# A change to a kernel

A Trainium2 kernel in raw Bass. Each change is traced through the code before it is run; then its result is given, and at the end why.

## The inputs

From the reference program:

~~~python
kernel_name = 'mk_adj_resnorm_d2_adj_r2_402dfb'
_drawn_inputs = setup_inputs
def setup_inputs(seed: int=0):
    np.random.seed(seed)
    _w = jnp.asarray
    def _rec_inputs():
        import jax
        import jax.numpy as jnp
        _gk = jax.random.key(seed)
        x = -0.0005207 + 1.001 * jax.random.normal(jax.random.fold_in(_gk, 1), (8192, 128), jnp.float32)
        _a = jax.random.bernoulli(jax.random.fold_in(_gk, 2), 0.000976562, (8192, 8192))
        _a = jnp.logical_or(_a, jnp.swapaxes(_a, -1, -2))
        _a = jnp.logical_or(_a, jnp.eye(8192, dtype=bool))
        _af = _a.astype(jnp.float32)
        _af = _af * jax.random.uniform(jax.random.fold_in(_gk, 3), (8192, 8192), jnp.float32, 0.05, 1)
        adj = _af
        return (x, adj)
    x, adj = _rec_inputs()
    def _L0_gnn_setup():
        import jax, jax.numpy as jnp
        import numpy as np
        N = 8192
        F_IN = 128
        F_OUT = 128
        key = jax.random.key(seed)
        k1, k2, k3, k4 = jax.random.split(key, 4)
        x = jax.random.normal(k1, (N, F_IN), dtype=jnp.float32)
        adj = jax.random.uniform(k2, (N, N), dtype=jnp.float32)
        bound = 1.0 / np.sqrt(2 * F_IN)
        W = jax.random.uniform(k3, (F_OUT, 2 * F_IN), minval=-bound, maxval=bound, dtype=jnp.float32)
        b = jax.random.uniform(k4, (F_OUT,), minval=-bound, maxval=bound, dtype=jnp.float32)
        return {'x': x, 'adj': adj, 'W': W, 'b': b}
    _L0_gnn_all = _L0_gnn_setup()
    _L0_gnn_in = {k: v for k, v in _L0_gnn_all.items() if k in ('W', 'b')}
    del _L0_gnn_all
    def _L1_gnn_setup():
        import jax, jax.numpy as jnp
        import numpy as np
        N = 4096
        IN_DIM = 128
        OUT_DIM = 128
        EDGE_P = 0.002
        key = jax.random.key(seed)
        k1, k2, k3, k4 = jax.random.split(key, 4)
        H = jax.random.normal(k1, (N, IN_DIM), dtype=jnp.float32)
        A = (jax.random.uniform(k2, (N, N)) < EDGE_P).astype(jnp.float32)
        limit = np.sqrt(6.0 / (IN_DIM + OUT_DIM)).astype(np.float32)
        W = jax.random.uniform(k3, (OUT_DIM, IN_DIM), minval=-limit, maxval=limit, dtype=jnp.float32)
        bound = 1.0 / np.sqrt(IN_DIM)
        b = jax.random.uniform(k4, (OUT_DIM,), minval=-bound, maxval=bound, dtype=jnp.float32)
        return {'H': H, 'A': A, 'W': W, 'b': b}
    _L1_gnn_all = _L1_gnn_setup()
    _L1_gnn_in = {k: v for k, v in _L1_gnn_all.items() if k in ('W', 'b')}
    del _L1_gnn_all
    return {'x': x, 'adj': adj, 'L0_gnn_W': _L0_gnn_in['W'], 'L0_gnn_b': _L0_gnn_in['b'], 'L1_gnn_W': _L1_gnn_in['W'], 'L1_gnn_b': _L1_gnn_in['b']}
def setup_inputs(seed=0):
    import zlib
    import numpy as np
    out = dict(_drawn_inputs(seed))
    spreads = {}
    factors = {}
    for name, (base, spread) in spreads.items():
        noise = np.random.default_rng([zlib.crc32(name.encode()), seed]).standard_normal(out[name].shape)
        drawn = base * np.exp(spread * noise) if base else spread * noise
        out[name] = jnp.asarray(drawn.astype(out[name].dtype))
    for name, factor in factors.items():
        out[name] = (out[name] * factor).astype(out[name].dtype)
    return out
~~~

## The kernel

This version passes the check below.

~~~python
import concourse.bass as bass
from concourse import mybir
from contextlib import ExitStack
P = 128
F = 128
MB = 512
KC = MB // P
NB = 16
SB = 4
TILE = KC * MB
RAW = 4
STAGED = 4
AHEAD = 3
LAST = F - 1
EPS = 1e-5
TINY = 1.2e-38
def row_steps(row):
    s, r = divmod(row, SB)
    fresh = [("F", row, j) for j in range(SB * s, NB)]
    double = [("D", row, j) for j in range(SB * s)]
    late = [("L", SB * u + r, SB * (s - 1) + v) for u in range(s) for v in range(SB)]
    mixed = fresh[:8]
    for n, step in enumerate(double):
        mixed += [step, late[n]] + fresh[8 + n:9 + n]
    return mixed + fresh[8 + len(double):]
def last_steps():
    c = NB - SB
    head = [(0, c), (0, c + 1), (0, c + 2), (1, c), (1, c + 1), (1, c + 2), (2, c), (0, c + 3), (2, c + 1),
            (1, c + 3), (2, c + 2), (2, c + 3)]
    return [("X", *at) for at in head + [(i, j) for i in range(3, NB) for j in range(c, NB)]]
STEPS = [step for row in range(NB) for step in row_steps(row)] + last_steps()
COUNT = len(STEPS)
END0 = [max(t for t, (kind, i, _) in enumerate(STEPS) if i == row and kind in "FD") for row in range(NB)]
OWN = {row: max(t for t, (kind, i, _) in enumerate(STEPS) if i == row and kind == "D") for row in range(SB, NB)}
END1 = [max(t for t, (kind, i, _) in enumerate(STEPS) if i == row and kind == "X") for row in range(NB)]
LATE = [t for t, (kind, _, _) in enumerate(STEPS) if kind == "L"]
GROUPS = [LATE[n:n + SB] for n in range(0, len(LATE), SB)]
SCALE = [7] * (NB - 1) + [6]
DIAGONAL = [t for t, (kind, i, j) in enumerate(STEPS) if kind in "LX" and i == j]
def two_layers(nc, tiles, x_t, w0_t, w1_t, b0, b1, eye, out):
    fp32, fp32r = mybir.dt.float32, mybir.dt.float32r
    ALU, ACT = mybir.AluOpType, mybir.ActivationFunctionType
    x1_spill = nc.dram_tensor("x1_spill", (NB, P, MB), fp32, kind="Internal").ap()
    low_spill = nc.dram_tensor("low_spill", (NB, P, MB), fp32, kind="Internal").ap()
    out_v = out.rearrange("(i c p) f -> i p c f", c=KC, p=P)
    def ended0(t):
        return [row for row in range(NB) if END0[row] == t]
    def scaled(t):
        return [row for row in range(NB) if END0[row] + SCALE[row] == t]
    def owned(t):
        return [row for row in OWN if OWN[row] == t]
    def ended1(t):
        return [row for row in range(NB) if END1[row] == t]
    def grouped(t):
        return [n for n in range(len(GROUPS)) if GROUPS[n][-1] == t]
    ctx = ExitStack()
    with ctx:
        def sb(name, shape, dt=fp32):
            return ctx.enter_context(nc.sbuf_tensor(name, shape, dt))
        def pb(name):
            return ctx.enter_context(nc.psum_tensor(name, [P, MB], fp32))
        def sem(name):
            return ctx.enter_context(nc.semaphore(name))
        def chunked(t):
            return t.rearrange("p (c f) -> p c f", c=KC)
        z_hi = sb("z_hi", [P, NB, KC, F], fp32r)
        z_lo = sb("z_lo", [P, NB, KC, F], fp32r)
        g_hi = sb("g_hi", [P, NB, KC, F], fp32r)
        g_lo = sb("g_lo", [P, NB, KC, F], fp32r)
        a_hi = sb("a_hi", [P, 2, KC, MB], fp32r)
        a_lo = sb("a_lo", [P, 2, KC, MB], fp32r)
        raw = sb("raw", [P, RAW * TILE + MB])
        acc_t = sb("acc_t", [P, MB])
        wide = sb("wide", [P, MB])
        h = sb("h", [P, MB])
        x1 = sb("x1", [P, MB])
        low_own = sb("low_own", [P, MB])
        low_late = raw[:, RAW * TILE:RAW * TILE + MB]
        wn_t = sb("wn_t", [P, F])
        ws_t = sb("ws_t", [P, F])
        w1c = sb("w1c", [P, F])
        ident = sb("ident", [P, P])
        not_last = sb("not_last", [P, 1])
        b0_col = sb("b0_col", [P, 1])
        b0_last = sb("b0_last", [P, 1])
        eps = sb("eps", [P, KC])
        minus_one = sb("minus_one", [P, KC])
        minus_half = sb("minus_half", [P, 2 * KC])
        stats = sb("stats", [P, KC, 6])
        mean_var = sb("mean_var", [P, KC, 2])
        deg_pos = sb("deg_pos", [P, KC])
        pow_in = sb("pow_in", [P, 2 * KC])
        pow_out = sb("pow_out", [P, 2 * KC])
        g_scale = sb("g_scale", [P, KC])
        dinv = sb("dinv", [P, NB * KC])
        mean_var2 = sb("mean_var2", [P, 3, KC, 2])
        pow_in2 = sb("pow_in2", [P, KC])
        rstd2 = sb("rstd2", [P, 3, KC])
        shift2 = sb("shift2", [P, 3, KC])
        h_v, x1_v, g_raw = chunked(h[:, :]), chunked(x1[:, :]), chunked(wide[:, :])
        averager, w1_raw, b1_row = (low_own[:, n * F:(n + 1) * F] for n in range(3))
        staged = [h[:, :], x1[:, :], low_own[:, :], low_late]
        x1_back = z_hi[:, :, :, :].bitcast(fp32)
        low_back = z_lo[:, :, :, :].bitcast(fp32).rearrange("p j c f -> p j (c f)")
        sum_t = [acc_t, wide]
        relu_v = chunked(low_late)
        h2 = [chunked(t[:, :]) for t in (h, x1, low_own)]
        acc0, acc1, own, ps_tr, late0, late1 = (pb(n) for n in ("acc0", "acc1", "own", "ps_tr", "late0", "late1"))
        acc = [acc0, acc1]
        late = [late0, late1]
        ps_z = [chunked(t[:, :]) for t in (late0, late1, ps_tr, own)]
        last_sum = [acc0, own, acc1]
        ps_out = [chunked(t[:, :]) for t in late]
        tr_v = chunked(ps_tr[:, :])
        s_wnld, s_wn = sem("wn_loaded"), sem("wn_shifted")
        s_const, s_fill = sem("const_loaded"), sem("constants_filled")
        s_w, s_w1fill, s_w1ld, s_mean, s_w1 = (sem(n) for n in ("ws_ready", "w1_room_filled", "w1_loaded",
                                                                "w1_mean_in_psum", "w1_centred"))
        s_xs = [sem(f"x_staged{n}") for n in range(STAGED)]
        s_zp, s_zh, s_z = sem("z_in_psum"), sem("z_hi_ready"), sem("z_ready")
        s_raw = [sem(f"raw_loaded{n}") for n in range(RAW)]
        s_diag = sem("one_added")
        s_hi, s_lo = sem("a_hi_ready"), sem("a_lo_ready")
        s_hifree, s_lofree = sem("a_hi_multiplied"), sem("a_lo_multiplied")
        s_xt, s_row, s_oa = sem("x_t_loaded"), sem("layer0_row_done"), sem("acc_t_ready")
        s_tr, s_h, s_stat = sem("h_in_psum"), sem("h_ready"), sem("stats_ready")
        s_rstd, s_gr, s_gh, s_g = sem("powers_ready"), sem("g_raw_ready"), sem("g_hi_ready"), sem("g_ready")
        s_x1, s_x1st = sem("x1_ready"), sem("x1_stored")
        s_own, s_ownst = sem("own_low_copied"), sem("own_low_stored")
        s_sum, s_latest = sem("late_low_copied"), sem("late_low_stored")
        s_x1back, s_x1last = sem("x1_back"), sem("last_x1_moved")
        s_lowback, s_lowlast = sem("low_back"), sem("last_low_back")
        s_lowfull = [sem(f"full_low{u}_back") for u in range(NB // SB - 1)]
        s_acc, s_pj, s_relu = sem("row_sum_ready"), sem("row_projected"), sem("relu_ready")
        s_res, s_stat2, s_rstd2 = sem("residual_added"), sem("last_stats_ready"), sem("last_powers_ready")
        s_y = sem("y_ready")
        s_yst = [sem(f"y_stored{n}") for n in range(3)]
        s_ylast = sem("last_y_stored")
        s_dve, s_pool = sem("dve_step"), sem("pool_step")
        block = ctx.enter_context(nc.Block())
        @block.sync
        def _(sp):
            def load_x(j):
                if j >= STAGED:
                    sp.wait_ge(s_zp, j - STAGED + 1)
                sp.dma_start(staged[j % STAGED], x_t[:, j * MB:(j + 1) * MB]).then_inc(s_xs[j % STAGED], 16)
            sp.dma_start(wn_t[:, :], w0_t[F:2 * F, :]).then_inc(s_wnld, 16)
            load_x(0)
            for t, (_, row, col) in enumerate(STEPS):
                if t >= RAW:
                    sp.wait_ge(s_lo, t - RAW + 1)
                n = t % RAW
                sp.dma_start(raw[:, n * TILE:(n + 1) * TILE], tiles[row * NB + col, :, :]).then_inc(s_raw[n], 16)
                if t == 0:
                    load_x(1)
                    load_x(2)
                elif t + 2 < NB:
                    load_x(t + 2)
            sp.wait_ge(s_y, NB)
            n = (NB - 1) % 3
            sp.dma_start(out_v[NB - 1, :, :, :], h2[n]).then_inc(s_ylast, 16)
            for n in range(3):
                sp.wait_ge(s_yst[n], 16 * len(range(n, NB - 1, 3)))
            sp.wait_ge(s_ylast, 16)
        @block.scalar
        def _(act):
            def round_z(j):
                act.wait_ge(s_zp, j + 1)
                nc.scalar.activation(z_hi[:, j, :, 0:LAST], ps_z[j % len(ps_z)][:, :, 0:LAST], ACT.Copy
                                     ).then_inc(s_zh, 1)
            def round_tile(t):
                n = t % RAW
                act.wait_ge(s_raw[n], 16 * (t // RAW + 1))
                if t in DIAGONAL:
                    act.wait_ge(s_diag, DIAGONAL.index(t) + 1)
                if t >= 2:
                    act.wait_ge(s_hifree, t - 1)
                    act.wait_ge(s_lo, t - 1)
                nc.scalar.activation(a_hi[:, t % 2, :, :],
                                     raw[:, n * TILE:(n + 1) * TILE].rearrange("p (c m) -> p c m", c=KC),
                                     ACT.Copy).then_inc(s_hi, 1)
            def copy_row(row):
                act.wait_ge(s_row, row + 1)
                nc.scalar.activation(acc_t[:, :], acc[row % 2][:, :], ACT.Identity, bias=b0_col[:, 0:1]
                                     ).then_inc(s_oa, 1)
            def copy_own(row):
                act.wait_ge(s_lofree, OWN[row] + 1)
                if row == SB:
                    act.wait_ge(s_w1, 1)
                else:
                    act.wait_ge(s_ownst, 16 * (row - SB))
                nc.scalar.activation(low_own[:, :], own[:, :], ACT.Copy).then_inc(s_own, 1)
            def fetch_h(row):
                act.wait_ge(s_tr, row + 1)
                if row > 0:
                    act.wait_ge(s_x1, row)
                nc.scalar.activation(h_v[:, :, 0:LAST], tr_v[:, :, 0:LAST], ACT.Copy).then_inc(s_h, 1)
            def round_g(row):
                act.wait_ge(s_gr, row + 1)
                nc.scalar.activation(g_hi[:, row, :, :], g_raw, ACT.Copy).then_inc(s_gh, 1)
            def relu(row):
                act.wait_ge(s_pj, row + 1)
                if row == 0:
                    act.wait_ge(s_latest, 16 * len(GROUPS))
                else:
                    act.wait_ge(s_res, row)
                for c in range(KC):
                    k = row * KC + c
                    done = nc.scalar.activation(relu_v[:, c, :], ps_out[row % 2][:, c, :], ACT.Relu,
                                                scale=dinv[:, k:k + 1])
                done.then_inc(s_relu, 1)
            def finish(row):
                act.wait_ge(s_rstd2, row + 1)
                n = row % 3
                for c in range(KC):
                    done = nc.scalar.activation(h2[n][:, c, :], h2[n][:, c, :], ACT.Identity,
                                                bias=shift2[:, n, c:c + 1], scale=rstd2[:, n, c:c + 1])
                done.then_inc(s_y, 1)
            for j in range(AHEAD):
                round_z(j)
            for t in range(COUNT + 9):
                if t < COUNT:
                    round_tile(t)
                if 2 <= t and t + 1 < NB:
                    round_z(t + 1)
                for row in ended0(t - 2):
                    copy_row(row)
                for row in owned(t - 2):
                    copy_own(row)
                for row in ended0(t - 3):
                    fetch_h(row)
                for row in ended1(t - 3):
                    relu(row)
                for row in scaled(t - 1):
                    round_g(row)
                for row in ended1(t - 8):
                    finish(row)
        @block.vector
        def _(dve):
            def step_done(op, n):
                op.then_inc(s_dve, 1)
                dve.wait_ge(s_dve, n)
            dve.wait_ge(s_wnld, 16)
            nc.vector.tensor_scalar(wn_t[:, 0:LAST], wn_t[:, 0:LAST], wn_t[:, LAST:F], None, ALU.subtract
                                    ).then_inc(s_wn, 1)
            nc.vector.memset(z_hi[:, :, :, LAST:F].bitcast(fp32), 1.0)
            nc.vector.memset(z_lo[:, :, :, LAST:F].bitcast(fp32), 0.0)
            nc.vector.memset(eps[:, :], EPS)
            nc.vector.memset(minus_one[:, :], -1.0)
            nc.vector.memset(minus_half[:, :], -0.5).then_inc(s_fill, 1)
            def rest_of_z(j):
                dve.wait_ge(s_zh, j + 1)
                nc.vector.tensor_tensor(z_lo[:, j, :, 0:LAST], ps_z[j % len(ps_z)][:, :, 0:LAST],
                                        z_hi[:, j, :, 0:LAST].bitcast(fp32), ALU.subtract).then_inc(s_z, 1)
            def prepare_self():
                dve.wait_ge(s_const, 4 * 16)
                nc.vector.tensor_scalar(ws_t[:, 0:LAST], ws_t[:, 0:LAST], ws_t[:, LAST:F], None, ALU.subtract)
                nc.vector.tensor_scalar(not_last[:, :], ident[:, LAST:P], -1.0, 1.0, ALU.mult, ALU.add)
                step_done(nc.vector.tensor_scalar(b0_col[:, :], b0_col[:, :], b0_last[:, 0:1], None, ALU.subtract), 1)
                nc.vector.tensor_tensor(b0_col[:, :], b0_col[:, :], ident[:, LAST:P], ALU.add)
                step_done(nc.vector.memset(ws_t[:, LAST:F], 0.0), 2)
                step_done(nc.vector.tensor_tensor(ws_t[:, 0:LAST], ws_t[:, 0:LAST], ident[:, 0:LAST], ALU.add), 3)
                nc.vector.tensor_scalar(ws_t[:, 0:LAST], ws_t[:, 0:LAST], ident[:, LAST:P], None, ALU.subtract
                                        ).then_inc(s_w, 1)
            def room_for_w1():
                nc.vector.memset(h_v[:, :, LAST:F], 0.0)
                nc.vector.memset(averager, 1.0 / F)
                nc.vector.memset(b1_row, 0.0).then_inc(s_w1fill, 1)
            START = 4
            def centre_w1():
                dve.wait_ge(s_mean, 1)
                step_done(nc.vector.tensor_tensor(w1c[:, :], w1_raw, own[:, 0:F], ALU.subtract), START + 1)
                nc.vector.scalar_tensor_tensor(w1c[:, :], w1c[:, :], not_last[:, 0:1], b1_row, ALU.mult, ALU.add
                                               ).then_inc(s_w1, 1)
            def add_one(t):
                n = t % RAW
                dve.wait_ge(s_raw[n], 16 * (t // RAW + 1))
                across = raw[:, n * TILE:n * TILE + KC * (MB + P)].rearrange("p (c m) -> p c m", c=KC)[:, :, 0:P]
                nc.vector.tensor_tensor(across, across, ident[:, :].unsqueeze(1).to_broadcast([P, KC, P]), ALU.add
                                        ).then_inc(s_diag, 1)
            def rest_of_tile(t):
                dve.wait_ge(s_hi, t + 1)
                if t >= 2:
                    dve.wait_ge(s_lofree, t - 1)
                n = t % RAW
                nc.vector.tensor_tensor(a_lo[:, t % 2, :, :],
                                        raw[:, n * TILE:(n + 1) * TILE].rearrange("p (c m) -> p c m", c=KC),
                                        a_hi[:, t % 2, :, :].bitcast(fp32), ALU.subtract).then_inc(s_lo, 1)
            def statistics(from_h, into, step, signal):
                for c in range(KC):
                    done = nc.vector.bn_stats(stats[:, c, :], from_h[:, c, :])
                step_done(done, step)
                for c in range(KC):
                    done = nc.vector.bn_aggr(into[:, c, :], stats[:, c, :])
                done.then_inc(signal, 1)
            def measure(row):
                dve.wait_ge(s_h, row + 1)
                dve.wait_ge(s_w1fill, 1)
                if row > 0:
                    dve.wait_ge(s_rstd, row)
                nc.vector.tensor_scalar(deg_pos[:, :], tr_v[:, :, LAST], 0.0, None, ALU.is_gt)
                nc.vector.tensor_scalar(pow_in[:, KC:2 * KC], tr_v[:, :, LAST], TINY, None, ALU.max)
                statistics(h_v, mean_var, START + row + (row > 0), s_stat)
            def scale_g(row):
                dve.wait_ge(s_rstd, row + 1)
                nc.vector.tensor_tensor(g_raw[:, :, 0:LAST], h_v[:, :, 0:LAST],
                                        g_scale[:, :].unsqueeze(2).to_broadcast([P, KC, LAST]), ALU.mult
                                        ).then_inc(s_gr, 1)
            def rest_of_g(row):
                dve.wait_ge(s_gh, row + 1)
                nc.vector.tensor_tensor(g_lo[:, row, :, :], g_raw, g_hi[:, row, :, :].bitcast(fp32), ALU.subtract
                                        ).then_inc(s_g, 1)
            def normalise(row):
                if row > 0:
                    dve.wait_ge(s_x1st, 16 * row)
                for c in range(KC):
                    done = nc.vector.tensor_scalar(x1_v[:, c, :], h_v[:, c, :], mean_var[:, c, 0:1],
                                                   pow_out[:, c:c + 1], ALU.subtract, ALU.mult)
                done.then_inc(s_x1, 1)
            def copy_late(n):
                dve.wait_ge(s_lofree, GROUPS[n][-1] + 1)
                if n > 0:
                    dve.wait_ge(s_latest, 16 * n)
                nc.vector.tensor_copy(low_late, late[n % 2][:, :]).then_inc(s_sum, 1)
            def add_low(row):
                dve.wait_ge(s_lofree, END1[row] + 1)
                if row == 0:
                    dve.wait_ge(s_lowback, 16 * (NB - NB // SB))
                elif row == NB - 1:
                    dve.wait_ge(s_lowlast, 16)
                elif row % SB == SB - 1:
                    dve.wait_ge(s_lowfull[row // SB], 16)
                if row >= 2:
                    dve.wait_ge(s_pj, row - 1)
                nc.vector.tensor_tensor(sum_t[row % 2][:, :], last_sum[row % 3][:, :], low_back[:, row, :], ALU.add
                                        ).then_inc(s_acc, 1)
            def residual(row):
                dve.wait_ge(s_relu, row + 1)
                if row >= 3:
                    dve.wait_ge(s_yst[row % 3], 16 * (row // 3))
                elif row == 2:
                    dve.wait_ge(s_ownst, 16 * (NB - SB))
                elif row == 1:
                    dve.wait_ge(s_x1last, 16)
                else:
                    dve.wait_ge(s_x1back, 16 * (NB - 1))
                nc.vector.tensor_tensor(h2[row % 3], relu_v, x1_back[:, row, :, :], ALU.add).then_inc(s_res, 1)
            def measure_last(row):
                dve.wait_ge(s_res, row + 1)
                statistics(h2[row % 3], mean_var2[:, row % 3, :, :], START + NB + row + 1, s_stat2)
            for j in range(AHEAD):
                rest_of_z(j)
            for t in range(COUNT + 5):
                if t < COUNT:
                    rest_of_tile(t)
                if t + 2 in DIAGONAL:
                    add_one(t + 2)
                if 2 <= t and t + 1 < NB:
                    rest_of_z(t + 1)
                if t == 6:
                    prepare_self()
                if t == NB + 1:
                    room_for_w1()
                if t == NB + 8:
                    centre_w1()
                for row in ended1(t - 1):
                    add_low(row)
                for n in grouped(t - 2):
                    copy_late(n)
                for row in ended0(t - 3):
                    measure(row)
                for row in ended1(t - 3):
                    residual(row)
                for row in ended1(t - 4):
                    measure_last(row)
                for row in scaled(t):
                    scale_g(row)
                for row in scaled(t - 1):
                    rest_of_g(row)
                for row in scaled(t - 2):
                    normalise(row)
        @block.gpsimd
        def _(pool):
            pool.wait_ge(s_zp, 3)
            pool.dma_start(ws_t[:, :], w0_t[0:F, :]).then_inc(s_const, 16)
            pool.dma_start(ident[:, :], eye).then_inc(s_const, 16)
            pool.dma_start(b0_col[:, :], b0).then_inc(s_const, 16)
            pool.dma_start(b0_last[:, :], b0[LAST:F, :].to_broadcast([P, 1])).then_inc(s_const, 16)
            pool.dma_start(wide[:, :], x_t[:, 0:MB]).then_inc(s_xt, 16)
            pool.wait_ge(s_fill, 1)
            def load_w1():
                pool.wait_ge(s_w1fill, 1)
                pool.dma_start(w1_raw, w1_t).then_inc(s_w1ld, 16)
                pool.dma_start(b1_row[LAST:F, :], b1).then_inc(s_w1ld, 16)
            def powers(row):
                pool.wait_ge(s_stat, row + 1)
                nc.gpsimd.tensor_tensor(pow_in[:, 0:KC], mean_var[:, :, 1], eps[:, :], ALU.add).then_inc(s_pool, 1)
                pool.wait_ge(s_pool, 3 * row + 1)
                nc.gpsimd.tensor_tensor(pow_out[:, :], pow_in[:, :], minus_half[:, :], ALU.pow).then_inc(s_pool, 1)
                pool.wait_ge(s_pool, 3 * row + 2)
                at = dinv[:, row * KC:(row + 1) * KC]
                nc.gpsimd.tensor_tensor(at, pow_out[:, KC:2 * KC], deg_pos[:, :], ALU.mult).then_inc(s_pool, 1)
                pool.wait_ge(s_pool, 3 * row + 3)
                nc.gpsimd.tensor_copy(g_raw[:, :, LAST], at)
                nc.gpsimd.tensor_tensor(g_scale[:, :], pow_out[:, 0:KC], at, ALU.mult).then_inc(s_rstd, 1)
            def store_own(row):
                pool.wait_ge(s_own, row - SB + 1)
                pool.dma_start(low_spill[row, :, :], low_own[:, :]).then_inc(s_ownst, 16)
            def store_x1(row):
                pool.wait_ge(s_x1, row + 1)
                pool.dma_start(x1_spill[row, :, :], x1[:, :]).then_inc(s_x1st, 16)
            def load_xt(row):
                pool.wait_ge(s_g, row)
                pool.dma_start(wide[:, :], x_t[:, row * MB:(row + 1) * MB]).then_inc(s_xt, 16)
            def store_late(n):
                row = STEPS[GROUPS[n][0]][1]
                pool.wait_ge(s_sum, n + 1)
                if n < SB:
                    pool.dma_start(low_spill[row, :, :], low_late).then_inc(s_latest, 16)
                else:
                    pool.wait_ge(s_latest, 16 * n)
                    if row >= SB:
                        pool.wait_ge(s_ownst, 16 * (row - SB + 1))
                    pool.dma_start(low_spill[row, :, :], low_late, accum_op=ALU.add).then_inc(s_latest, 16)
            def x1_back_in(t, col):
                pool.wait_ge(s_lofree, t + 1)
                pool.wait_ge(s_x1st, 16 * (col + 1))
                pool.dma_start(x1_back[:, col, :, :].rearrange("p c f -> p (c f)"), x1_spill[col, :, :]
                               ).then_inc(s_x1back, 16)
            def low_back_in(t, col, groups, signal):
                pool.wait_ge(s_lofree, t + 1)
                pool.wait_ge(s_latest, 16 * groups)
                if col >= SB:
                    pool.wait_ge(s_ownst, 16 * (col - SB + 1))
                pool.dma_start(low_back[:, col, :], low_spill[col, :, :]).then_inc(signal, 16)
            def move_last_x1():
                pool.wait_ge(s_x1, NB)
                pool.dma_start(x1_back[:, NB - 1, :, :].rearrange("p c f -> p (c f)"), x1[:, :]
                               ).then_inc(s_x1last, 16)
            def powers_last(row):
                n = row % 3
                pool.wait_ge(s_stat2, row + 1)
                nc.gpsimd.tensor_tensor(pow_in2[:, :], mean_var2[:, n, :, 1], eps[:, :], ALU.add)
                nc.gpsimd.tensor_tensor(shift2[:, n, :], mean_var2[:, n, :, 0], minus_one[:, :], ALU.mult
                                        ).then_inc(s_pool, 1)
                pool.wait_ge(s_pool, 3 * NB + 2 * row + 1)
                nc.gpsimd.tensor_tensor(rstd2[:, n, :], pow_in2[:, :], minus_half[:, 0:KC], ALU.pow
                                        ).then_inc(s_pool, 1)
                pool.wait_ge(s_pool, 3 * NB + 2 * row + 2)
                nc.gpsimd.tensor_tensor(shift2[:, n, :], shift2[:, n, :], rstd2[:, n, :], ALU.mult
                                        ).then_inc(s_rstd2, 1)
            def store_y(row):
                pool.wait_ge(s_y, row + 1)
                pool.dma_start(out_v[row, :, :, :], h2[row % 3]).then_inc(s_yst[row % 3], 16)
            held = [(t, col) for t, (kind, row, col) in enumerate(STEPS) if row == NB - 1 and kind in "FD"]
            held_by = {col: t for t, col in held}
            full = {SB * u + SB - 1: len(GROUPS) - NB // SB + 2 + u for u in range(NB // SB - 1)}
            for t in range(COUNT + 9):
                if t == NB + 1:
                    load_w1()
                for row in owned(t - 2):
                    store_own(row)
                for n in grouped(t - 2):
                    store_late(n)
                for row in ended0(t - 3):
                    powers(row)
                for row in scaled(t - 2):
                    store_x1(row)
                    if row + 1 < NB:
                        load_xt(row + 1)
                    else:
                        move_last_x1()
                for at, col in held:
                    if t == max(at + 2, END0[NB - 2] + 9) and col < NB - 1:
                        x1_back_in(at, col)
                        if col not in full:
                            low_back_in(at, col, len(GROUPS) - NB // SB + 1, s_lowback)
                for col in full:
                    if t == GROUPS[full[col] - 1][-1] + 5:
                        low_back_in(held_by[col], col, full[col], s_lowfull[col // SB])
                if t == END0[NB - 1] + 4:
                    low_back_in(END0[NB - 1], NB - 1, len(GROUPS), s_lowlast)
                for row in ended1(t - 4):
                    powers_last(row)
                for row in ended1(t - 8):
                    if row < NB - 1:
                        store_y(row)
        @block.tensor
        def _(pe):
            pe.wait_ge(s_wn, 1)
            def project_x(j):
                pe.wait_ge(s_xs[j % STAGED], 16 * (j // STAGED + 1))
                if j >= len(ps_z):
                    pe.wait_ge(s_z, j - len(ps_z) + 1)
                for c in range(KC):
                    done = nc.tensor.matmul(ps_z[j % len(ps_z)][:, c, :], staged[j % STAGED][:, c * P:(c + 1) * P],
                                            wn_t[:, :], start=True, stop=True)
                done.then_inc(s_zp, 1)
            def high(bank, t, hi, lo, first):
                for c in range(KC):
                    for part in (lo, hi):
                        done = nc.tensor.matmul(bank[:, :], part[:, c, :], a_hi[:, t % 2, c, :],
                                                start=first and c == 0 and part is lo, stop=False)
                return done
            def low(bank, t, hi, final):
                for c in range(KC):
                    done = nc.tensor.matmul(bank[:, :], hi[:, c, :], a_lo[:, t % 2, c, :], start=False,
                                            stop=final and c == KC - 1)
                return done
            def add_x(row):
                if row == 0:
                    pe.wait_ge(s_w, 1)
                pe.wait_ge(s_xt, 16 * (row + 1))
                nc.tensor.matmul(acc[row % 2][:, :], ws_t[:, :], wide[:, :], start=False, stop=True
                                 ).then_inc(s_row, 1)
            def turn_row(row):
                pe.wait_ge(s_oa, row + 1)
                if row > 0:
                    pe.wait_ge(s_stat, row)
                for c in range(KC):
                    done = nc.tensor.transpose(ps_tr[:, c * P:(c + 1) * P], acc_t[:, c * P:(c + 1) * P], ident[:, :])
                done.then_inc(s_tr, 1)
            def mean_of_w1():
                pe.wait_ge(s_w1ld, 2 * 16)
                nc.tensor.matmul(own[:, 0:F], averager, w1_raw, start=True, stop=True).then_inc(s_mean, 1)
            def project_row(row):
                pe.wait_ge(s_acc, row + 1)
                if row < 2:
                    pe.wait_ge(s_sum, len(GROUPS))
                else:
                    pe.wait_ge(s_relu, row - 1)
                for c in range(KC):
                    done = nc.tensor.matmul(ps_out[row % 2][:, c, :], sum_t[row % 2][:, c * P:(c + 1) * P], w1c[:, :],
                                            start=True, stop=True)
                done.then_inc(s_pj, 1)
            def layer0_tile(t, row, col, double):
                if t in (0, END0[row - 1] + 1, END0[row - 1] + 2) and row >= 2:
                    pe.wait_ge(s_oa, row - 1)
                if row == 0:
                    pe.wait_ge(s_z, col + 1)
                pe.wait_ge(s_hi, t + 1)
                z = z_hi[:, col, :, :], z_lo[:, col, :, :]
                g = g_hi[:, col, :, :], g_lo[:, col, :, :]
                opens = STEPS[t - 1][1] != row and STEPS[t][2] == SB * (row // SB)
                done = high(acc[row % 2], t, *z, opens or t == 0)
                if double:
                    if col == 0:
                        if row == SB:
                            pe.wait_ge(s_w1, 1)
                        else:
                            pe.wait_ge(s_own, row - SB)
                    if row % SB == 0:
                        pe.wait_ge(s_g, col + 1)
                    done = high(own, t, *g, col == 0)
                done.then_inc(s_hifree, 1)
                pe.wait_ge(s_lo, t + 1)
                done = low(acc[row % 2], t, z[0], False)
                if double:
                    done = low(own, t, g[0], t == OWN[row])
                done.then_inc(s_lofree, 1)
                if t == END0[row]:
                    add_x(row)
            def late_tile(t, col):
                n, v = divmod(LATE.index(t), SB)
                if v == 0 and n >= 2:
                    pe.wait_ge(s_sum, n - 1)
                pe.wait_ge(s_g, col + 1)
                pe.wait_ge(s_hi, t + 1)
                high(late[n % 2], t, g_hi[:, col, :, :], g_lo[:, col, :, :], v == 0).then_inc(s_hifree, 1)
                pe.wait_ge(s_lo, t + 1)
                low(late[n % 2], t, g_hi[:, col, :, :], v == SB - 1).then_inc(s_lofree, 1)
            def last_tile(t, row, col):
                bank = last_sum[row % 3]
                if col == NB - SB:
                    if row == 1:
                        pe.wait_ge(s_own, NB - SB)
                    elif row == 2:
                        pe.wait_ge(s_oa, NB)
                    elif row >= 3:
                        pe.wait_ge(s_acc, row - 2)
                if row < 3:
                    pe.wait_ge(s_g, col + 1)
                pe.wait_ge(s_hi, t + 1)
                high(bank, t, g_hi[:, col, :, :], g_lo[:, col, :, :], col == NB - SB).then_inc(s_hifree, 1)
                pe.wait_ge(s_lo, t + 1)
                low(bank, t, g_hi[:, col, :, :], col == NB - 1).then_inc(s_lofree, 1)
            for j in range(AHEAD):
                project_x(j)
            for t in range(COUNT + 2):
                if t < COUNT:
                    kind, row, col = STEPS[t]
                    if kind in "FD":
                        layer0_tile(t, row, col, kind == "D")
                    elif kind == "L":
                        late_tile(t, col)
                    else:
                        last_tile(t, row, col)
                if t + AHEAD < NB:
                    project_x(t + AHEAD)
                if t == NB + 6:
                    mean_of_w1()
                for row in ended0(t - 1):
                    turn_row(row)
                for row in ended1(t - 1):
                    project_row(row)
def kernel(x, adj, L0_gnn_W, L0_gnn_b, L1_gnn_W, L1_gnn_b):
    import numpy as np
    import concourse.bacc as bacc
    from concourse.bass_utils import run_bass_kernel_spmd
    x, adj, w0, w1, b0, b1 = (np.asarray(a) for a in (x, adj, L0_gnn_W, L1_gnn_W, L0_gnn_b, L1_gnn_b))
    n, nb = x.shape[0], x.shape[0] // MB
    tiles = adj.reshape(nb, MB, nb, KC, P).transpose(0, 2, 4, 3, 1)
    arrays = {
        "tiles": np.ascontiguousarray(tiles).reshape(nb * nb, P, KC * MB),
        "x_t": np.ascontiguousarray(x.T),
        "w0_t": np.ascontiguousarray(w0.T),
        "w1_t": np.ascontiguousarray(w1.T),
        "b0": np.ascontiguousarray(b0.reshape(F, 1)),
        "b1": np.ascontiguousarray(b1.reshape(1, F)),
        "eye": np.eye(P, dtype=np.float32),
    }
    nc = bacc.Bacc("TRN2", target_bir_lowering=False, num_devices=1)
    fp32 = mybir.dt.float32
    args = [nc.dram_tensor(name, a.shape, fp32, kind="ExternalInput").ap() for name, a in arrays.items()]
    out = nc.dram_tensor("out", (n, F), fp32, kind="ExternalOutput").ap()
    two_layers(nc, *args, out)
    result = run_bass_kernel_spmd(nc, [arrays], core_ids=[0])
    return result.results[0]["out"]
~~~

## The check

Each version is built for the chip and then run in the instruction-level simulator with its race detector on. The run must end, and the outputs must be finite and agree with the reference within bounds. A version can fail by a data race, a semaphore race, a deadlock, NaN or inf, wrong values, a read of memory that it has not written, or a refusal by the build. The simulator fills memory that was never written with NaN and refuses most reads of bytes that still belong to an earlier tile.

## Change 1, to the kernel above

~~~diff
--- before.py
+++ after.py
@@ -19,10 +19,7 @@
     fresh = [("F", row, j) for j in range(SB * s, NB)]
     double = [("D", row, j) for j in range(SB * s)]
     late = [("L", SB * u + r, SB * (s - 1) + v) for u in range(s) for v in range(SB)]
-    mixed = fresh[:8]
-    for n, step in enumerate(double):
-        mixed += [step, late[n]] + fresh[8 + n:9 + n]
-    return mixed + fresh[8 + len(double):]
+    return fresh + double + late
 def last_steps():
     c = NB - SB
     head = [(0, c), (0, c + 1), (0, c + 2), (1, c), (1, c + 1), (1, c + 2), (2, c), (0, c + 3), (2, c + 1),
~~~

### Trace

1. The single hunk is in `row_steps`. It returns `fresh + double + late` in place of the interleaving. It touches the order in `STEPS`, and through it `END0`, `OWN`, `LATE`, `GROUPS`, `DIAGONAL` and every schedule keyed on them. No buffer, bank, shape or semaphore declaration changes.

2. Numbers. Rows 0-3 have 16 F steps each, unchanged, t=0..63. Rows 4-7 have 12 F, 4 D, 4 L (20 each, to 143). Rows 8-11 have 8 F, 8 D, 8 L (24 each, to 239). Rows 12-15 have 4 F, 12 D, 12 L (28 each, to 351). The order of `LATE` is the same, so there are still 96 L steps in 24 groups, each one row with v=0..3. `END0[row]` now lies before all L steps of that row.

3. Does `acc[row % 2]` get opened correctly? Row 5 starts at 84; `END0[4]` is 79, so 84 is not in `(0, END0[row - 1] + 1, END0[row - 1] + 2)` and the `s_oa` wait is skipped. The preceding step is L with row 0, and col 4 equals `SB * (row // SB)`, so `opens` is true. Bank acc1 was last read by `copy_row(3)`. PE already waited in `turn_row(3)`: `pe.wait_ge(s_oa, row + 1)`, value 4, at t=64. The skipped wait was covered. Inside a row, the first D has a predecessor of the same row, so nothing reopens.

4. Are the g operands ready? Row 4's D steps are 76..79 and its L steps 80..83; g(3) is made at DVE iteration 63+8=71. Row 8's D steps are 152..159; END0[7] is 139, so g(7) comes at 147. The `s_g` waits remain and are satisfiable.

5. Late banks now fill in adjacent groups. Row 12: F 240-243, D 244-255, L 256-267. Groups end at 259, 263, 267, and `copy_late` runs at 261, 265, 269. PE opens the third group at 264 after `pe.wait_ge(s_sum, n - 1)`, which needs the copy at DVE 261. That iteration needs `s_lofree` only for tile 259, already issued, plus the previous group's store. Pool issues `store_late` at 261, 265, 269, each before DVE needs it. `load_xt` at pool 264 waits for g at DVE 263, which precedes copy 265. No cycle in a middle row.

6. The `own` bank: `copy_own` runs at OWN+2, now equal to END0+2, behind `s_lofree`; the next row's first D waits `s_own`. `store_own` comes in the same pool iteration number. These stay ordered.

7. Row 15: F 324-327, D 328-339, L 340-351. `END0[15]` is 339. Groups 21, 22, 23 end at 343, 347, 351. `store_late` for them is issued under `for n in grouped(t - 2)`, at pool iterations 345, 349, 353.

8. Read-backs with `held`: the first is col 12 at t=324+2=326, waiting for 21 groups. Group 20 ends at 323, stored at 325, so that closes. The `full` reads at 348, 352, 356 follow stores 345, 349, 353 for 22, 23 and 24 groups; these close by themselves.

9. Does the last read-back still come after the stores? `if t == END0[NB - 1] + 4` is now 343, and it calls `low_back_in(END0[NB - 1], NB - 1, len(GROUPS), s_lowlast)`. Inside stands `pool.wait_ge(s_latest, 16 * groups)`, that is 384. Only `store_late` increments `s_latest`, by 16 each. By pool iteration 343 only groups 0..20 have been issued, giving 336. The missing 48 come from pool instructions at 345, 349 and 353, behind this wait in the same instruction stream. In the old order the last D was 350 and the last L 351, so this wait stood at 354, after the store at 353.

10. Can anything else raise `s_latest`? No other `then_inc(s_latest` is printed. Pool therefore never passes 343. DVE's `copy_late(22)` then stalls on `s_latest` 352, and `powers_last`, `store_y` and sync's `s_y` wait never complete.

11. Could a race come earlier? `low_late` is rewritten only after `s_latest` 16*n. Accumulating stores wait for the previous store and for `s_ownst`, which meets the Trainium skill's DMA rule to wait on completion before another access of the same bytes. The diagonal add follows `s_raw`, and ScalarE waits `s_diag`. `wide` passes through `s_g` and `s_rstd`. Nothing unordered was found before t=343.

12. Weighing: the pool's wait for 384 with 336 reachable is certain on every schedule. The forecast is a deadlock on the GpSimd queue near the end of layer 0's last row.

Verdict before the run: it deadlocks (chance of passing: 2 in 100).

### Result

The version deadlocked.

~~~text
DeadlockException: Deadlock detected!
simulate(): machine quiescent with 15 timeline(s) still parked — deadlock:
  Core 0: PL waits for an instruction of its own.
  Core 0: PL is stuck at I-5382 (EventSemaphore, just before kernel.py:432): late_low_stored (Sem140) is 336 and must be >= 384. PL I-5386 (DMACopy, kernel.py:421) would add 16, but comes 3 instructions after this wait, on the same engine; 2 more instructions would add to it.
  Core 0: SP is stuck at I-786 (DMACopy, kernel.py:150): a_lo_ready (Sem122) is 350 and must be >= 351. DVE I-4515 (TensorTensor, kernel.py:283) would add 1, but comes 2 instructions after I-4512, where DVE is stuck; 65 more instructions would add to it.
  Core 0: PE is stuck at I-12014 (Matmult, kernel.py:504): a_lo_ready (Sem122) is 350 and must be >= 351. DVE I-4515 (TensorTensor, kernel.py:283) would add 1, but come
~~~

## Trying a fix

Steps 9 and 10 found it: `late_low_stored` at 336, needing 384, is `s_latest` after 21 of 24 groups. PL I-5386, a later store, waits behind it. The final `low_back_in` must follow `GROUPS[-1]`'s store; moving only that call keeps the new step order and its count.

~~~diff
--- before.py
+++ after.py
@@ -476,5 +476,5 @@
                     if t == GROUPS[full[col] - 1][-1] + 5:
                         low_back_in(held_by[col], col, full[col], s_lowfull[col // SB])
-                if t == END0[NB - 1] + 4:
+                if t == max(END0[NB - 1] + 4, GROUPS[-1][-1] + 3):
                     low_back_in(END0[NB - 1], NB - 1, len(GROUPS), s_lowlast)
                 for row in ended1(t - 4):
~~~

The read-back moves from iteration 343 to 354, after the stores at 345, 349 and 353, so 384 becomes reachable. Nothing before `add_low(15)` needs `s_lowlast`. The `full` reads at 348, 352 and 356 follow their stores, and x1's last move at 347 needs only `s_x1`. The remaining risk is a race in the final layer hidden by the stop; its bank and buffer waits still appear to cover the earlier END0[15], so passing is likely. Chance of passing: 90 in 100.

The patched version passed the check.

The run confirms that the build passes with the final read-back at 354 and the new step order kept; the patched version was not run on a chip. The patch cures the fault and adds no wait; the call only moves from 343 to 354. The `held` test with `END0[NB - 2] + 9` is another place worth keying to `GROUPS`: its first read-back, at 326, follows group 20's store at 325 by one iteration.

## Why change 1 failed

On an in-order queue, a wait has to stand after those instructions of that queue without whose increments its count cannot be reached. The rule comes from the code and the message. Before the change, the last D step stood next to the last L step, so an offset from `END0` also cleared the last store. A chip would hang too; the Trainium skill's page on debugging hangs lists unsatisfiable semaphore waits as a cause.

The trace in hindsight. Steps 9 and 10 decided it, and both hold. Step 10's prediction that `copy_late(22)` stalls on 352 fits `a_lo_ready` at 350: DVE finishes tile 349 and then meets that copy. Step 8 also holds, and its first read-back closes with one iteration to spare. The failing run reported no race before it stopped, which agrees with step 11, but it stopped before the X steps; the patched version passes with the same step order and shows no second fault.

To carry over. When a list of steps is reordered, recompute each issue point derived from it, such as `END0[NB - 1] + 4`, and check that every wait on an in-order queue still comes after the instructions on that same queue whose increments its count needs.
